# A change to a kernel

A Trainium2 kernel in raw Bass. Each change is traced through the code before it is run; then its result is given, and at the end why.

## The inputs

From the reference program:

~~~python
kernel_name = 'mk_gps_d1_gnn_r8_4f2f99'
~~~

The reference program's inputs, by name, type and shape:

~~~text
x: float32 [12500, 256]
src: int32 [200000]
dst: int32 [200000]
edge_weight: float32 [200000]
L0_gnn_W: float32 [256, 256]
L0_gnn_b: float32 [256]
L0_mix_Wq: float32 [256, 256]
L0_mix_Wkv: float32 [512, 256]
L0_mix_Wproj: float32 [256, 256]
L0_mix_bproj: float32 [256]
L0_ffn_Wg: float32 [256, 8]
L0_ffn_bg: float32 [8]
L0_ffn_bias: float32 [8]
L0_ffn_W1: float32 [8, 256, 512]
L0_ffn_b1: float32 [8, 512]
L0_ffn_W2: float32 [8, 512, 256]
L0_ffn_b2: float32 [8, 256]
~~~

## The kernel

This version passes the check below. Parts that the changes do not touch are left out, as marked.

~~~python
from contextlib import ExitStack
from concourse.bass import DynSlice
class Steps:
    def __init__(self, eng, sem):
        self.eng, self.sem, self.base, self.count = eng, sem, 0, 0
    def done(self, instruction):
        instruction.then_inc(self.sem, 1)
        self.count += 1
    def settle(self):
        self.eng.wait_ge(self.sem, self.base + self.count)
    def mark(self):
        return self.base + self.count
    def reach(self, mark):
        self.eng.wait_ge(self.sem, mark)
    def enter(self, turn, per_turn):
        self.before, self.per_turn = self.count, per_turn
        self.base, self.count = turn * per_turn + self.before, 0
    def leave(self, turns):
        assert self.count == self.per_turn, (self.count, self.per_turn)
        self.base, self.count = 0, self.before + turns * self.per_turn
def load_offsets(eng, name, row, first, count, top):
# ... lines 22 to 27 stand in the diff
    from concourse import mybir
    F32, BF16, I32 = mybir.dt.float32, mybir.dt.bfloat16, mybir.dt.int32
    ALU, ACT, AX = mybir.AluOpType, mybir.ActivationFunctionType, mybir.AxisListType.X
    ds = bass.ds
    Offset = bass.IndirectOffsetOnAxis
    P = 128
    N, C = x.shape
    E = src.shape[0]
    KC = C // P
    NB = -(-N // P)
    LAST = N - (NB - 1) * P
    PAIRS = NB // 2
    HEADS, HD = 8, 32
    EXPERTS, _, HID = ffn_W1.shape
    KH = HID // P
    EPS = 1e-5
    NG = -(-E // P)
    GC = 21
    K = -(-NG // GC)
# ... lines 47 to 53 left out
    STEP = 3
    M = K // STEP
    GS = STEP * GC
    CG = GC * P
    R = 32
    G8 = 8
    PER = R // G8
    SLOTS = P * R
    PIECES = 4
# ... lines 63 to 75 stand in the diff
    XGROUPS = -(-NB // XG)
    assert MIX_TURN + 1 + PAIRS < TURNS_G and 2 * PAIRS == NB and MIX_TURN % 2 and RING == 2 * SETS
# ... lines 78 to 81 left out
    HALF_PAIRS = [TURNS_1 * TURN, (TURNS - TURNS_1) * TURN]
    HALF_BEGIN = [0, HALF_PAIRS[0]]
    NBX = 2 * max(HALF_PAIRS)
    CR = C + 4
# ... lines 86 to 93 left out
    h_table = nc.dram_tensor("h_table", (NB * P, C), F32, kind="Internal").ap()
# ... lines 95 to 99 left out
    with ExitStack() as whole:
        def sem(name):
            return whole.enter_context(nc.semaphore(name))
        def sb(name, shape, dtype, scope=whole):
            return scope.enter_context(nc.sbuf_tensor(name, shape, dtype))
        ident = sb("ident", [P, P], F32)
        tri = sb("tri", [P, P], BF16)
        ones_bf = sb("ones_bf", [P, P], BF16)
        row_mean = sb("row_mean", [P, NB, 2], F32)
        rstd = sb("rstd", [P, NB], F32)
        stats = sb("stats", [P, TB, 6], F32)
# ... lines 111 to 117 stand in the diff
        block_g = sb("block_g", [P, NCOL, 2], BF16, sorting)
        counts = sb("counts", [P, K, GC, 2], F32, sorting)
        place_f = sb("place_f", [P, K, GC, 2], F32, sorting)
# ... lines 121 to 129 left out
        tiles_i = sb("tiles_i", [P, 1], I32, sorting)
        dest_i = sb("dest_i", [P, K, PER], I32, sorting)
        dest_f = sb("dest_f", [P, STEP, PER], F32, sorting)
        slot_group = sb("slot_group", [P, STEP, PER], F32, sorting)
# ... lines 134 to 140 stand in the diff
        iota_b = sb("iota_b", [P, NB], BF16, sorting)
# ... lines 142 to 173 left out
        acc = sb("acc", [P, NB, CR], F32)
        acc_flat = acc[:, :, :].rearrange("p b c -> p (b c)")
        LENT = NB // 7 - 3
# ... lines 177 to 191 stand in the diff
        row_ok = sb("row_ok", [P, 2, P], F32, early)
        bias_row = sb("bias_row", [P, C], F32, early)
        message = sb("message", [P, SETS, SET, C], F32, early)
# ... lines 195 to 212 left out
        select = sb("select", [P, 2, SET, P], F32, early)
# ... lines 214 to 248 left out
        bank = [whole.enter_context(nc.psum_tensor(f"bank{i}", [P, 512], F32)) for i in range(8)]
# ... lines 250 to 252 left out
        s_dve = sem("s_dve")
# ... lines 254 to 275 left out
        s_tables = sem("s_tables")
# ... lines 277 to 290 left out
        s_back_psum = sem("s_back_psum")
# ... lines 292 to 299 stand in the diff
        s_std = sem("s_std")
# ... lines 301 to 310 left out
        s_v_psum = sem("s_v_psum")
# ... lines 312 to 317 left out
        s_q_psum = sem("s_q_psum")
        s_q_split = sem("s_q_split")
        s_q = sem("s_q")
        s_den = sem("s_den")
# ... lines 322 to 328 stand in the diff
        s_agg = sem("s_agg")
# ... lines 330 to 367 left out
        PARTS = [(0, 1), (1, 5), (5, 9), (9, RSEG)]
# ... lines 369 to 386 left out
        BANK_BATCHES = 512 // (2 * GS)
        @block.sync
        def _(sp):
# ... lines 390 to 416 left out
            for h in range(G8):
                wide = lists[h * LIST:h * LIST + TC * P // G8, :].rearrange("(p t) c -> p (t c)", p=P)
                sp.dma_start(wide.rearrange("p (n c) -> p n c", c=2 * C),
                             zeros_list[:, 0:C].bitcast(BF16).unsqueeze(1).to_broadcast([P, TC * PIECES // (2 * C), 2 * C])).then_inc(s_zeroed, 16)
# ... lines 421 to 439 left out
            for slot in range(4):
                sp.wait_ge(s_xt_out[slot], STORED[slot])
# ... lines 442 to 451 stand in the diff
                    sp.dma_start(w_nat[:, 2:6, :], mix_Wkv.rearrange("(a p) c -> p a c", p=P)).then_inc(s_wload, 16)
                    sp.dma_start(w_nat[:, 6:8, :], mix_Wproj.rearrange("(a p) c -> p a c", p=P)).then_inc(s_wload, 16)
# ... lines 454 to 463 stand in the diff
                             xt_dram[ds(pair, 1), :, :].rearrange("a p n -> p (a n)")).then_inc(s_xt_in[half], 16)
            bring_xt(PAIRS - 1, 0)
            bring_xt(0, 1)
            def bring_x(i, half):
                pair = i * 2 + (half - MIX_TURN - 1)
                if isinstance(pair, int) and pair == PAIRS - 1:
                    sp.wait_ge(s_mix, pair - 1)
                    load_last_pair(sp, x_in[:, half, :, :], s_x_in[half])
                else:
# ... lines 473 to 506 stand in the diff
                if turn < TURNS - 1:
# ... lines 508 to 536 left out
            def load_unit(half, unit, u, slot, first=False):
# ... lines 538 to 540 left out
                sp.dma_start(fx[:, slot, :, :], x_units[half][ds(unit, 1), :, :, :].rearrange("a p j c -> p (a j) c")).then_inc(s_fx[slot], 16)
# ... lines 542 to 558 left out
        def _(pool):
# ... lines 560 to 565 left out
            for half in range(2):
                pool.iota(blank_rows[:, half, :, C:C + 1], [[P, 2], [0, 1]], base=2 * P * HALF_BEGIN[1 - half], channel_multiplier=1,
                          allow_small_or_imprecise_dtypes=True)
# ... lines 569 to 572 left out
            pool.iota(slot_group[:, :, :], [[0, STEP], [1, PER]], base=0, channel_multiplier=PER,
                      allow_small_or_imprecise_dtypes=True)
            steps.done(pool.iota(spill_at[:, :, :], [[0, -(-K // 4)], [SLOTS // G8, 4]], base=TC * P // G8, channel_multiplier=0,
                                 allow_small_or_imprecise_dtypes=True))
            steps.done(pool.memset(is_block[:, :], 1.0))
            pool.memset(eps_col[:, :], EPS)
# ... lines 579 to 584 stand in the diff
            pool.affine_select(out=spill_at[:, :, :], in_=spill_at[:, :, :], pattern=[[0, -(-K // 4)], [0, 4]], compare_op=ALU.is_ge,
                               fill=0.0, base=-NB, channel_multiplier=1)
            pool.affine_select(out=is_block[:, :], in_=is_block[:, :], pattern=[[0, 1]], compare_op=ALU.is_ge,
# ... lines 588 to 598 left out
            pool.affine_select(out=diff_f[:, :], in_=ident[:, :], pattern=[[-1, P]], compare_op=ALU.not_equal,
                               fill=-1.0, base=1, channel_multiplier=1).then_inc(s_const, 1)
            def pass_gate():
                pool.sem_inc(s_passed, 1)
            pool.wait_ge(s_zeroed, 16 * G8)
            for c in range(K):
# ... lines 605 to 607 left out
                for i in range(PER):
                    pool.indirect_dma_start(
                        out=lists, out_offset=Offset(ap=dest_i[:, c, i:i + 1], axis=0),
                        in_=placed[:, c % 4, i * G8 * PIECES:(i + 1) * G8 * PIECES], in_offset=None).then_inc(s_listed[c % 4], 16)
            for i in range(4):
                pool.wait_ge(s_listed[i], LISTED[i])
# ... lines 614 to 624 stand in the diff
            steps.settle()
            pool.affine_select(out=row_ok[:, 1, :], in_=row_ok[:, 1, :], pattern=[[0, P]], compare_op=ALU.is_ge,
                               fill=0.0, base=LAST - 1, channel_multiplier=-1)
# ... lines 628 to 634 left out
            pool.engine_nop().then_inc(s_late, 1)
            pool.wait_ge(s_first_w, 48)
# ... lines 637 to 663 stand in the diff
            pool.iota(table[:, :, C + KH:C + KH + 1], [[1, EXPERTS], [0, 1]], base=-EXPERTS, channel_multiplier=0,
                      allow_small_or_imprecise_dtypes=True)
            pool.iota(iota_x[:, :], [[1, 1]], base=0, channel_multiplier=1,
                      allow_small_or_imprecise_dtypes=True).then_inc(s_const, 1)
# ... lines 668 to 671 left out
            pool.affine_select(out=last_ok[:, :], in_=last_ok[:, :], pattern=[[0, 1]], compare_op=ALU.is_ge,
                               fill=0.0, base=LAST - 1, channel_multiplier=-1).then_inc(s_const, 1)
# ... lines 674 to 678 left out
            def send(half, i):
                b, k = 2 * HALF_BEGIN[half] + i // 2, i % 2
                pool.indirect_dma_start(
                    out=x_sorted[half], out_offset=Offset(ap=token_pos[:, b, k:k + 1], axis=0),
                    in_=acc[:, b, :], in_offset=None).then_inc(s_sent[half], 16)
            def add_unit(u, slot, ring):
# ... lines 685 to 688 left out
                for j in range(2):
                    pool.indirect_dma_start(
                        out=out, out_offset=Offset(ap=row_of[:, ring, j:j + 1], axis=0),
                        in_=fy[:, slot, j, :], in_offset=None, compute_op=ALU.add).then_inc(s_y_out, 16)
# ... lines 693 to 717 left out
        def _(act):
# ... lines 719 to 725 left out
            def row_stats(j):
                first, n = XG * j, min(XG, NB - XG * j)
                act.wait_ge(s_x_group[j % 3], 16 * (j // 3 + 1) if j < XGROUPS - 1 else 16 * (j // 3 + 3))
                rows_of = x_buf[:, j % 3 * 4:j % 3 * 4 + 4, :].rearrange("p g (u c) -> p (g u) c", u=2)
# ... lines 730 to 769 left out
            for i in range(TURNED):
                act.wait_ge(s_turned, i + 1)
                ps = bank[7 - 2 * (i % 2)]
# ... lines 773 to 835 left out
            def copy_weights():
                for i in range(4):
                    act.wait_ge(s_wt_psum, i + 1)
                    ps = bank[i][:, :].rearrange("p (k a n) -> p k a n", k=KC, a=2)
                    into = [w_cat[:, :, 2 * C:3 * C], w_cat[:, :, 0:C], w_cat[:, :, C:2 * C], wp_t[:, :, :]][i]
                    act.activation(into.rearrange("p k (a n) -> p k a n", a=2), ps, ACT.Copy).then_inc(s_wt, 1)
            def fill_acc(piece):
                act.activation(acc[:, 7 * piece:7 * piece + 7, 0:C], bias_row[:, :].unsqueeze(1).to_broadcast([P, 7, C]),
                               ACT.Copy).then_inc(s_acc_made, 1)
            join(0)
            for seg in range(RSEG):
                if seg + 1 < RSEG:
# ... lines 848 to 859 left out
            def split_k(unit, first=False):
# ... lines 861 to 865 left out
                act.wait_ge(s_v_psum, unit + 1)
                if not first:
                    act.wait_ge(s_ctx, unit)
                made = bank[5][:, :].rearrange("p (u h c) -> p u h c", u=2, h=KC)
                if first:
                    act.activation(v_sb[:, 0, :, 0:P], made[:, 0, :, :], ACT.Copy)
                    act.activation(v_sb[:, 1, :, 0:P], made[:, 1, :, :], ACT.Identity, scale=row_ok[:, 1, 0:1]).then_inc(s_v, 1)
                else:
                    act.activation(v_sb[:, :, :, 0:P], made, ACT.Copy).then_inc(s_v, 1)
# ... lines 875 to 878 left out
            def split_q(g, first=False):
                act.wait_ge(s_q_psum, g + 1)
                if first:
                    act.wait_ge(s_k, PAIRS)
# ... lines 883 to 910 left out
            def softmax_exp(half):
                act.wait_ge(s_route, half * 2 + 1)
                blocks = slice(HALF_BEGIN[half] * 2, (HALF_BEGIN[half] + HALF_PAIRS[half]) * 2)
# ... lines 914 to 945 left out
        def _(pe):
# ... lines 947 to 994 left out
            def look(m):
# ... lines 996 to 1000 left out
                for c in range(STEP):
                    pe.wait_ge(s_hot_t, m * STEP + c + 1)
                    for g in range(GC):
                        at = 4 * (c * GC + g)
# ... lines 1005 to 1008 left out
                for i in range(STEP * PER):
                    c, u = i // PER, i % PER
                    at = C + 3 * i
# ... lines 1012 to 1026 left out
            def transpose_rows(g):
# ... lines 1028 to 1030 left out
                for k in range(KC):
                    for u in range(2):
                        at = u * C + k * P
# ... lines 1034 to 1036 left out
            def project(g):
# ... lines 1038 to 1040 left out
                for u in range(2):
                    for k in range(KC):
                        at = (k * 2 + u) * P
# ... lines 1044 to 1046 left out
            pe.wait_ge(s_tables, 4)
# ... lines 1048 to 1063 left out
            pe.wait_ge(s_xt, PAIRS)
            pe.wait_ge(s_h_read, PAIRS)
            pe.wait_ge(s_late, 1)
            def join(seg):
                pe.wait_ge(s_read_back[seg % 2], 16 * (seg // 2 + 1))
                if seg >= 2:
                    pe.wait_ge(s_joined, seg - 1)
                for h in range(G8):
# ... lines 1072 to 1084 stand in the diff
                        for a in range(2):
                            last = nc.tensor.transpose(bank[i][:, (k * 2 + a) * P:(k * 2 + a + 1) * P],
# ... lines 1087 to 1089 left out
            for seg in range(RSEG):
                if seg + 1 < RSEG:
                    join(seg + 1)
# ... lines 1093 to 1098 stand in the diff
                    last = nc.tensor.matmul(bank[4 + seg % 2][:, c * P:(c + 1) * P], joined[:, seg % 2, :, c],
                                            ident_bf[:, :], start=True, stop=True)
                last.then_inc(s_back_psum, 1)
# ... lines 1102 to 1118 stand in the diff
                    for k in range(KC):
                        last = nc.tensor.matmul(ps[:, u * C:(u + 1) * C], xt_in[:, half, k, u * P:(u + 1) * P],
                                                w_cat[:, k, cols:cols + C], start=(k == 0), stop=(k == KC - 1))
                last.then_inc(signal, 1)
            def context(first=False):
                for u in range(2):
                    for h in range(KC):
                        at, k_cols = h * (P + 1), act_kq[:, u * C + h * P:u * C + (h + 1) * P]
# ... lines 1127 to 1336 left out
        def _(dve):
# ... lines 1338 to 1343 left out
            bits_1, source, target, weight = flat(bits), flat(src_i), flat(dst_i), flat(w_in)
# ... lines 1345 to 1349 left out
            V.engine_nop().then_inc(s_block, 1)
            dve.wait_ge(s_const, 3)
# ... lines 1352 to 1358 stand in the diff
                    if d > 3:
# ... lines 1360 to 1388 left out
                V.scalar_tensor_tensor(word_2, bits_1, 1 << 14, source, ALU.bitwise_or, ALU.bitwise_or).then_inc(s_words, 1)
            other = ranks_and_words()
            for b in range(M):
# ... lines 1392 to 1394 left out
                V.tensor_tensor(onehot[:, b % 2, :, :].rearrange("p g (n u) -> p g n u", u=2),
                                block_g[:, b * GS:(b + 1) * GS, :].unsqueeze(2).to_broadcast([P, GS, NB // 2, 2]),
                                iota_b[:, :].rearrange("p (n u) -> p n u", u=2).unsqueeze(1).to_broadcast([P, GS, NB // 2, 2]),
                                ALU.is_equal).then_inc(s_hots, 1)
# ... lines 1399 to 1414 left out
            V.tensor_tensor(row_shift[:, :], row_neg[:, :], row_scale[:, :], ALU.mult).then_inc(s_row_scale, 1)
# ... lines 1416 to 1424 left out
            here, step, turn = run, 1, 0
            while step < K:
                there = run_n[:, 1 + turn % 2, :]
                steps.done(V.tensor_copy(there[:, 0:step], here[:, 0:step]))
# ... lines 1429 to 1441 stand in the diff
            steps.done(V.tensor_copy(run_f[:, 1, :], run_i[:, 1, :]))
# ... lines 1443 to 1451 left out
            steps.done(V.tensor_tensor(jump_bf[:, :, 2], run_f[:, 8, :], run_f[:, 1, :], ALU.mult))
            V.scalar_tensor_tensor(run_f[:, 4, :], run_f[:, 8, :], 1.0 / LIST, run_i[:, 3, :], ALU.mult, ALU.mult).then_inc(s_tables, 1)
# ... lines 1454 to 1461 stand in the diff
            steps.done(V.scalar_tensor_tensor(run_f[:, 7, :], run_f[:, 2, :], tiles_f[:, 1:2], run_f[:, 5, :],
                                              ALU.add, ALU.subtract))
            steps.settle()
            V.scalar_tensor_tensor(run_f[:, 7, :], run_f[:, 7, :], is_block[:, :], spill_at[:, :, :].rearrange("p a b -> p (a b)")[:, 0:K],
                                   ALU.mult, ALU.add).then_inc(s_tables, 1)
# ... lines 1467 to 1489 left out
            low = place_bf[:, :, :, :, :].rearrange("p k g h c -> p (k g h) c")
# ... lines 1491 to 1493 left out
            V.engine_nop().then_inc(s_tables, 1)
            pairs_q = iota_q[:, :].rearrange("p (n u) -> p n u", u=2).unsqueeze(1)
            def find_rows(c):
                dve.wait_ge(s_rows[c % STEP], 16 * (c // STEP + 1))
                V.tensor_scalar(hot_t[0:NB, c % STEP, :].rearrange("p (n j) -> p n j", n=3), rows[0:NB, c % STEP, :, 0:CG // 3], row_no[0:NB, :], None,
                                ALU.is_equal).then_inc(s_hot_t, 1)
            def find_third(c, n):
                if n == 0:
                    dve.wait_ge(s_rows[c % STEP], 16 * (c // STEP + 1))
                made = V.tensor_scalar(hot_t[0:NB, c % STEP, n * CG // 3:(n + 1) * CG // 3], rows[0:NB, c % STEP, n, 0:CG // 3], row_no[0:NB, :], None,
# ... lines 1504 to 1511 left out
            def found_step(m, ahead):
# ... lines 1513 to 1519 left out
                at = steps.mark()
# ... lines 1521 to 1528 left out
                at = steps.mark()
# ... lines 1530 to 1538 left out
            WORD_STEPS = 512 // (2 * GS)
# ... lines 1540 to 1544 left out
            def hot_words(c, hot_r_made, between):
# ... lines 1546 to 1555 left out
                at = c // STEP % WORD_STEPS * GS + i * GC
                words = bank[7][:, 2 * at:2 * (at + GC)].rearrange("p (g w) -> p g w", w=2)
                V.tensor_tensor(hot_w[:, i, :, :, :], hot_r[:, mine, :].unsqueeze(3).to_broadcast([P, GC, R, 2]),
                                words.unsqueeze(2).to_broadcast([P, GC, R, 2]), ALU.mult).then_inc(s_hot_w, 1)
# ... lines 1560 to 1565 left out
            for m in range(M):
# ... lines 1567 to 1572 left out
                made = steps.mark()
# ... lines 1574 to 1576 left out
                for c in range(STEP):
# ... lines 1578 to 1584 stand in the diff
                    dve.wait_ge(s_records, nth)
# ... lines 1586 to 1592 stand in the diff
                steps.settle()
                steps.done(V.tensor_scalar(fa, w2_i, (1 << 13) - 1, 3, ALU.bitwise_and, ALU.logical_shift_left))
# ... lines 1595 to 1601 left out
                steps.done(V.tensor_scalar(fa, records[:, part, 2].bitcast(F32), 0.0, lane[:, 0:1], ALU.is_equal, ALU.mult))
# ... lines 1603 to 1613 stand in the diff
                steps.settle()
# ... lines 1615 to 1618 left out
                V.tensor_copy(row_mean[:, ds(first_block, TB), :], turn_stats[:, :, :]).then_inc(s_var, 1)
# ... lines 1620 to 1637 left out
            dve.wait_ge(s_late, 3)
# ... lines 1639 to 1648 stand in the diff
                    ps = bank[(slot % 2) * 2 + j // 2][:, (j % 2) * C:(j % 2 + 1) * C]
                    added = V.tensor_tensor(to, to, ps, ALU.add)
                    if j < SET - 1:
                        steps.done(added)
                        steps.settle()
# ... lines 1654 to 1665 stand in the diff
                    add_set((slot - 1) % RING, blocks)
# ... lines 1667 to 1690 left out
            for slot in plain_turn(MIX_TURN // 2, 1):
                if slot == 0:
                    dve.wait_ge(s_ctx, PAIRS)
                    for h in range(KC):
                        at = h * (P + 1)
# ... lines 1696 to 1698 left out
                    V.engine_nop().then_inc(s_mixw, 1)
# ... lines 1700 to 1705 left out
            def add_mix(g, k):
                pair = acc[:, ds(g * 2, 2), 0:C]
                dve.wait_ge(s_mix, g + 1)
                dve.wait_ge(s_added, k)
                V.tensor_tensor(pair, pair, bank[6][:, :].rearrange("p (u c) -> p u c", u=2), ALU.add).then_inc(s_mix_added, 1)
                dve.wait_ge(s_mix_added, g + 1)
            def mix_turn(i, half, first=False):
                g = i * 2 + (half - MIX_TURN - 1)
                for slot in plain_turn(i, half):
# ... lines 1715 to 1721 left out
                    elif slot == 3:
# ... lines 1723 to 1727 left out
                        V.tensor_tensor(act_kq[:, :], act_kq[:, :], relu_kq[:, :], ALU.mult).then_inc(s_qn, 1)
            B1 = MIX_TURN // 2 + 1
# ... lines 1730 to 1739 left out
            for slot in plain_turn(end // 2, end % 2):
                if slot == 0:
                    add_mix(PAIRS - 1, end * SETS)
            for k in range((end + 1) * SETS, TSETS):
# ... lines 1744 to 1750 stand in the diff
            def read_logits(turn, half):
# ... lines 1752 to 1776 left out
            def route_half(half):
# ... lines 1778 to 1827 left out
                here, there, step = carry_a, carry_b, 1
                while step < nb:
# ... lines 1830 to 1832 left out
                    here, there, step = there, here, 2 * step
# ... lines 1834 to 1946 left out
~~~

## The check

Each version is built for the chip and then run in the instruction-level simulator with its race detector on. The run must end, and the outputs must be finite and agree with the reference within bounds. A version can fail by a data race, a semaphore race, a deadlock, NaN or inf, wrong values, a read of memory that it has not written, or a refusal by the build. The simulator fills memory that was never written with NaN and refuses most reads of bytes that still belong to an earlier tile. The race detector takes semaphore waits and drains, with what follows from them, as order. Queue order serves between TensorE's matmuls and transposes, except in the row-tile case below; on another engine it does not order a compute instruction's write after an earlier compute instruction's read, whatever the distance. It also counts as data races, when nothing orders them, two engines on one PSUM bank and 32-partition quadrant, reads included; two matmuls from different row tiles of one tiling mode into one bank and quadrant; and two Pool instructions in which different Q7 cores both read or both write the same 16 partitions, the cores being counted from each operand's start partition. A wait on an engine's compute instruction covers its earlier compute instructions. Most reads of SBUF or PSUM bytes last written under another tensor's name are refused, padding included.

## Change 1, to the kernel above

~~~diff
--- before.py
+++ after.py
@@ -22,6 +22,11 @@
     registers = name if isinstance(name, list) else [eng.alloc_register(f"{name}{i}") for i in range(count)]
     eng.load(registers, row[0:1, first:first + count] if isinstance(first, int) else row[0:1, DynSlice(first, count)])
     return [eng.snap(r, min_val=0, max_val=top) for r in registers]
+def load_counts(eng, registers, held, row, first, count, low, op_max):
+    eng.load(registers, row[0:1, first:first + count] if isinstance(first, int) else row[0:1, DynSlice(first, count)])
+    for r, h in zip(registers, held):
+        eng.reg_alu(h, r, low, op_max)
+    return held
 def gps_layer(nc, x, src, dst, edge_weight, gnn_W, gnn_b, mix_Wq, mix_Wkv, mix_Wproj, mix_bproj,
               ffn_Wg, ffn_bg, ffn_bias, ffn_W1, ffn_b1, ffn_W2, ffn_b2, out):
     import concourse.bass as bass
@@ -63,13 +68,17 @@
     PAD = 1 << 14
     assert NB * 2 * (G8 - 1) + CG <= SLOTS and K % STEP == 0 and NCOL >= NGP and M % 5 == 0 and TAIL_REST
     SET, SETS, RING = 4, 4, 8
-    TT = -(-((NG * P + NB * (P - 1)) // P) // SET) * SET
-    RSEG = -(-TT // P)
+    UNIT, KEYS = 16, 8
+    DENSE = -(-((E + NB * UNIT) // UNIT) // (P // UNIT))
+    GATHERS = -(-(DENSE + 1) // SET) * SET
+    GSETS = GATHERS // SET
+    TT = -(-(DENSE + NB - 1) // SET) * SET
+    RSEG = -(-GATHERS // P)
     TC = RSEG * P
     LIST = 1 << (TC * P // G8 + SLOTS // G8 - 1).bit_length()
     PART_MAX = 4
     TSETS = TT // SET
-    assert (TSETS // SETS + 1) * SETS * SET <= TC and TSETS % SETS
+    assert TSETS % SETS and P // UNIT <= KEYS and UNIT % G8 == 0 and KEYS * P << 3 <= 1 << 13 and GSETS <= TT <= 4 * 512
     TURNS_G = TSETS // SETS
     MIX_TURN = PAIRS
     XG = 8
@@ -111,7 +120,10 @@
         turn_stats = sb("turn_stats", [P, TB, 2], F32)
         turn_mark = sb("turn_mark", [P, 1], F32)
         eps_col = sb("eps_col", [P, 1], F32)
-        tiles_f = sb("tiles_f", [P, 4], F32)
+        tiles_f = sb("tiles_f", [P, 8], F32)
+        units_i = sb("units_i", [P, 3], I32)
+        tri_f = sb("tri_f", [P, P], F32)
+        both_sums = sb("both_sums", [P, P], BF16)
         sorting = ExitStack()
         record_0 = sb("record_0", [P, NCOL, 2], I32, sorting)
         rank_g = sb("rank_g", [P, NCOL], BF16, sorting)
@@ -134,7 +146,6 @@
         placed = sb("placed", [P, 4, P], BF16, sorting)
         blank_rows = sb("blank_rows", [P, 2, 2, CR], F32, sorting)
         zeros_list = sb("zeros_list", [P, C], F32, sorting)
-        tri_f = sb("tri_f", [P, P], F32, sorting)
         diff_f = sb("diff_f", [P, P], F32, sorting)
         ident_s = sb("ident_s", [P, P], BF16, sorting)
         half_mask = sb("half_mask", [P, 2], BF16, sorting)
@@ -177,15 +188,17 @@
         lent = acc_flat[:, 7 * LENT * CR:NB * CR]
         w_nat = lent[:, 0:8 * C].rearrange("p (a c) -> p a c", c=C)
         bias_in = lent[:, 8 * C:10 * C].rearrange("p (a c) -> p a c", c=C)
-        iota_tile = lent[:, 10 * C:10 * C + TC]
-        past_tile = lent[:, 10 * C + TC:10 * C + TC + TC // 2].bitcast(BF16)
-        assert 10 * C + TC + TC // 2 <= 21 * CR
+        iota_tile = lent[:, 10 * C:10 * C + TT]
+        past_tile = lent[:, 10 * C + TT:10 * C + TT + TT // 2].bitcast(BF16)
+        past_set = lent[:, 10 * C + TT + TT // 2:10 * C + TT + TT // 2 + GSETS // 2].bitcast(BF16)
+        assert 10 * C + TT + TT // 2 + GSETS // 2 <= 21 * CR and GSETS % 2 == 0
         early = ExitStack()
-        iota_n = sb("iota_n", [P, P], F32, early)
+        iota_n = sb("iota_n", [P, KEYS * P], F32, early)
         ident_bf = sb("ident_bf", [P, P], BF16, early)
         records = sb("records", [P, TC, 3], I32, early)
-        tile_row = sb("tile_row", [1, TC], I32, early)
-        gather_stage = sb("gather_stage", [P, RING, SET, 3], I32, early)
+        rows_of = sb("rows_of", [P, 2 * TT], I32, early)
+        acc_row, key_row, record_row, message_row = (rows_of[i:i + 1, 0:TT] for i in (0, 32, 64, 96))
+        need_row, free_row = rows_of[64:65, TT:2 * TT], rows_of[96:97, TT:TT + GSETS]
         w_cat = sb("w_cat", [P, KC, 3 * C], F32, early)
         wp_t = sb("wp_t", [P, KC, C], F32, early)
         head_mask = sb("head_mask", [P, P], F32, early)
@@ -292,8 +305,12 @@
         s_back_out = sem("s_back_out")
         s_records = sem("s_records")
         s_past = sem("s_past")
+        s_shared = sem("s_shared")
+        s_shared_psum = sem("s_shared_psum")
         s_tile_psum = sem("s_tile_psum")
         s_tile_row = sem("s_tile_row")
+        s_set_psum = sem("s_set_psum")
+        s_free_row = sem("s_free_row")
         s_wt_psum = sem("s_wt_psum")
         s_wt = sem("s_wt")
         s_var = sem("s_var")
@@ -322,7 +339,6 @@
         s_qn = sem("s_qn")
         s_mix = sem("s_mix")
         s_mix_added = sem("s_mix_added")
-        s_list = [sem(f"s_list{i}") for i in range(2)]
         s_message = [sem(f"s_message{i}") for i in range(SETS)]
         s_acc_made = sem("s_acc_made")
         s_select = sem("s_select")
@@ -442,10 +458,6 @@
                 sp.wait_ge(s_h_out[slot], STORED[slot])
             sp.dma_start(bias_in[:, 0, :], gnn_b.partition_broadcast(P)).then_inc(s_first_w, 16)
             sp.dma_start(bias_in[:, 1, :], mix_bproj.partition_broadcast(P)).then_inc(s_first_w, 16)
-            def stage_list(turn, half):
-                first_tile = turn * SETS * SET if isinstance(turn, int) else sp.snap(turn * (SETS * SET))
-                sp.dma_start(gather_stage[:, half * SETS:(half + 1) * SETS, :, :].rearrange("p s j w -> p (s j) w"),
-                             records[:, ds(first_tile, SETS * SET), :]).then_inc(s_list[half], 16)
             for seg in range(RSEG):
                 if seg == 2:
                     sp.dma_start(w_nat[:, 0:2, :], mix_Wq.rearrange("(a p) c -> p a c", p=P)).then_inc(s_wload, 16)
@@ -454,10 +466,6 @@
                 if seg >= 2:
                     sp.wait_ge(s_join_psum, seg - 1)
                 bring_list(seg)
-                if seg == 3:
-                    sp.wait_ge(s_records, 1)
-                    for half in range(2):
-                        stage_list(half, half)
             sp.wait_ge(s_records, len(PARTS))
             def bring_xt(pair, half):
                 sp.dma_start(xt_in[:, half, :, :].rearrange("p k n -> p (k n)"),
@@ -473,34 +481,26 @@
                     if not isinstance(pair, int):
                         sp.wait_ge(s_mix, pair - 1)
                     sp.dma_start(x_in[:, half, :, :], x_pairs[ds(pair, 1), :, :, :].rearrange("a p u c -> p (a u) c")).then_inc(s_x_in[half], 16)
-            def stage_turn(i, half, free=None, need=None, pair=None):
-                if pair is not None:
-                    sp.wait_ge(free, need)
-                    bring_xt(pair, half)
-                sp.wait_ge(s_agg, i * RING + (half * SETS + SETS - RING))
-                stage_list(i * 2 + half, half)
             def stage_context(i, half):
-                stage_turn(i, half, s_v_psum, i * 2 + (half - 1), i * 2 + (half - 1))
+                sp.wait_ge(s_v_psum, i * 2 + (half - 1))
+                bring_xt(i * 2 + (half - 1), half)
             def stage_mix(i, half):
-                stage_turn(i, half, s_q_psum, i * 2 + (half - MIX_TURN - 2), i * 2 + (half - MIX_TURN - 1))
+                sp.wait_ge(s_q_psum, i * 2 + (half - MIX_TURN - 2))
+                bring_xt(i * 2 + (half - MIX_TURN - 1), half)
                 bring_x(i, half)
             with sp.Fori(1, MIX_TURN // 2) as i:
                 for half in range(2):
                     stage_context(i, half)
             stage_context(MIX_TURN // 2, 0)
-            stage_turn(MIX_TURN // 2, 1)
             B1 = MIX_TURN // 2 + 1
             for half in range(2):
-                stage_turn(B1, half, s_v_psum, PAIRS, half)
+                sp.wait_ge(s_v_psum, PAIRS)
+                bring_xt(half, half)
                 bring_x(B1, half)
             with sp.Fori(B1 + 1, MIX_TURN) as i:
                 for half in range(2):
                     stage_mix(i, half)
             stage_mix(MIX_TURN, 0)
-            for t in range(MIX_TURN + 1 + PAIRS, TURNS_G):
-                stage_turn(t // 2, t % 2)
-            sp.wait_ge(s_agg, TURNS_G * SETS + SETS - RING)
-            stage_list(TURNS_G, TURNS_G % 2)
             sp.wait_ge(s_added, TSETS)
             def keep(turn):
                 first, end = turn * TB, turn * TB + TB
@@ -579,6 +579,7 @@
             pool.memset(counts[:, :, :, :], 0.0)
             steps.done(pool.memset(half_mask[:, :], 1.0))
             steps.done(pool.memset(ones_bf[:, :], 1.0))
+            pool.memset(both_sums[:, :], 1.0)
             steps.done(pool.memset(ident[:, :], 0.0))
             steps.done(pool.memset(tri_f[:, :], 1.0))
             steps.settle()
@@ -614,11 +615,11 @@
             for slot in range(4):
                 pool.wait_ge(s_xt_out[slot], STORED[slot])
                 pool.wait_ge(s_h_out[slot], STORED[slot])
-            pool.iota(iota_tile[:, :], [[1, TC]], base=0, channel_multiplier=0, allow_small_or_imprecise_dtypes=True)
+            pool.iota(iota_tile[:, :], [[1, TT]], base=0, channel_multiplier=0, allow_small_or_imprecise_dtypes=True)
             steps.done(pool.tensor_copy(ident_bf[:, :], ident[:, :]))
             steps.settle()
             pool.engine_nop().then_inc(s_late, 1)
-            pool.iota(iota_n[:, :], [[1, P]], base=0, channel_multiplier=0, allow_small_or_imprecise_dtypes=True)
+            pool.iota(iota_n[:, :], [[1, KEYS * P]], base=0, channel_multiplier=0, allow_small_or_imprecise_dtypes=True)
             pool.iota(lane[:, :], [[1, 1]], base=0, channel_multiplier=1, allow_small_or_imprecise_dtypes=True)
             steps.done(pool.memset(head_mask[:, :], 1.0))
             steps.done(pool.memset(row_ok[:, :, :], 1.0))
@@ -637,27 +638,26 @@
             steps.done(pool.tensor_tensor(bias_row[:, :], bias_in[:, 0, :], bias_in[:, 1, :], ALU.add))
             steps.settle()
             pool.engine_nop().then_inc(s_late, 1)
-            def gather_set(slot):
+            def gather_set(k):
                 pass_gate()
                 for j in range(SET):
                     pool.indirect_dma_start(
-                        out=message[:, slot % SETS, j, :], out_offset=None, in_=h_table,
-                        in_offset=Offset(ap=gather_stage[:, slot, j, 0:1], axis=0)).then_inc(s_message[slot % SETS], 16)
-            for slot in range(RING):
-                pool.wait_ge(s_list[slot // SETS], 16)
-                if slot >= SETS:
-                    pool.wait_ge(s_agg, slot - SETS + 1)
-                gather_set(slot)
-            with pool.Fori(1, TSETS // RING) as i:
-                for slot in range(RING):
-                    pool.wait_ge(s_list[slot // SETS], i * 16 + 16)
-                    pool.wait_ge(s_agg, i * RING + (slot - SETS + 1))
-                    gather_set(slot)
-            for slot in range(TSETS % RING):
-                k = TSETS // RING * RING + slot
-                pool.wait_ge(s_list[slot // SETS], TSETS // RING * 16 + 16)
-                pool.wait_ge(s_agg, k - SETS + 1)
-                gather_set(slot)
+                        out=message[:, k % SETS, j, :], out_offset=None, in_=h_table,
+                        in_offset=Offset(ap=records[:, k * SET + j, 0:1], axis=0)).then_inc(s_message[k % SETS], 16)
+            free_registers = [pool.alloc_register(f"free{i}") for i in range(8)]
+            free_held = [pool.alloc_register(f"free_held{i}") for i in range(8)]
+            part_ends = [b * P // SET for _, b in PARTS]
+            for k in range(GSETS):
+                if k == 0 or k in part_ends:
+                    pool.wait_ge(s_records, 1 + sum(k >= b for b in part_ends))
+                if k == SETS:
+                    pool.wait_ge(s_free_row, 1)
+                if k >= SETS:
+                    if (k - SETS) % 8 == 0:
+                        n = min(8, GSETS - k)
+                        free_from = load_counts(pool, free_registers[0:n], free_held[0:n], free_row, k, n, 1, ALU.max)
+                    pool.wait_ge(s_agg, free_from[(k - SETS) % 8])
+                gather_set(k)
             pool.wait_ge(s_added, TSETS)
             pool.iota(iota_e[:, 0, :], [[1, EXPERTS]], base=0, channel_multiplier=0, allow_small_or_imprecise_dtypes=True)
             pool.iota(iota_e[:, 1, :], [[1, EXPERTS]], base=-EXPERTS, channel_multiplier=0, allow_small_or_imprecise_dtypes=True)
@@ -1072,13 +1072,16 @@
                     last = nc.tensor.matmul(bank[6 + seg % 2][:, :], ident_bf[:, :], read_back[:, seg % 2, h, :],
                                             start=(h == 0), stop=(h == G8 - 1))
                 last.then_inc(s_join_psum, 1)
+            pe.wait_ge(s_shared, 1)
+            nc.tensor.matmul(bank[0][:, 0:1], tri_f[:, :], tiles_f[:, 4:5], start=True, stop=True).then_inc(s_shared_psum, 1)
             pe.wait_ge(s_past, 1)
-            for i in range(-(-TC // 512)):
-                n = min(512, TC - 512 * i)
-                nc.tensor.matmul(bank[i][0:1, 0:n], ones_bf[0:NB, 0:1], past_tile[0:NB, 512 * i:512 * i + n],
+            nc.tensor.matmul(bank[5][:, 0:GSETS], both_sums[0:NB, :], past_set[0:NB, :], start=True, stop=True).then_inc(s_set_psum, 1)
+            for i in range(-(-TT // 512)):
+                n = min(512, TT - 512 * i)
+                nc.tensor.matmul(bank[i][:, 0:n], both_sums[0:NB, :], past_tile[0:NB, 512 * i:512 * i + n],
                                  start=True, stop=True).then_inc(s_tile_psum, 1)
             def turn_weights():
-                pe.wait_ge(s_tile_row, -(-TC // 512))
+                pe.wait_ge(s_tile_row, 1)
                 pe.wait_ge(s_wload, 16 * 3)
                 for i in range(4):
                     for k in range(KC):
@@ -1093,6 +1096,8 @@
                 if seg == 5:
                     turn_weights()
                 pe.wait_ge(s_joined, seg + 1)
+                if seg == 1:
+                    pe.wait_ge(s_free_row, 1)
                 if seg >= 2:
                     pe.wait_ge(s_back_out, seg - 1)
                 for c in range(PIECES):
@@ -1102,17 +1107,22 @@
             pe.wait_ge(s_back_out, RSEG)
             pe.wait_ge(s_late, 2)
             pe.wait_ge(s_wt, 4)
+            message_flat = message[:, :, :, :].rearrange("p s j c -> p (s j c)")
+            message_registers = [pe.alloc_register(f"message{j}") for j in range(SET)]
+            need_registers = [pe.alloc_register(f"need{j}") for j in range(SETS)]
+            need_held = [pe.alloc_register(f"need_held{j}") for j in range(SETS)]
+            pe.wait_ge(s_tile_row, 2)
             def aggregate(k, slot, first=False):
+                at = load_offsets(pe, message_registers, message_row, k * SET, SET, (SETS * SET - 1) * C)
+                need = load_counts(pe, need_registers, need_held, need_row, k * SETS, SETS, 16 * SET, ALU.max)
+                for j in range(SETS):
+                    pe.wait_ge(s_message[j], need[j])
                 pe.wait_ge(s_select, k + 1)
-                if first:
-                    pe.wait_ge(s_message[slot % SETS], slot // SETS * 64 + 64)
-                else:
-                    pe.wait_ge(s_message[slot % SETS], (k - slot % SETS) * 16 + 64)
                 if not (first and slot < 2):
                     pe.wait_ge(s_added, k - 1)
                 for j in range(SET):
                     ps = bank[(slot % 2) * 2 + j // 2][:, (j % 2) * C:(j % 2 + 1) * C]
-                    last = nc.tensor.matmul(ps, select[:, slot % 2, j, :], message[:, slot % SETS, j, :], start=True, stop=True)
+                    last = nc.tensor.matmul(ps, select[:, slot % 2, j, :], message_flat[:, ds(at[j], C)], start=True, stop=True)
                 last.then_inc(s_agg, 1)
             def project_kv(half, ps, cols, signal):
                 for u in range(2):
@@ -1352,7 +1362,7 @@
             def ranks_and_words():
                 H = P // 2
                 steps.done(V.memset(flat(rank_a), 0.0))
-                steps.done(V.tensor_scalar(bits_1, source, P - 1, 3, ALU.bitwise_and, ALU.logical_shift_left))
+                steps.done(V.tensor_scalar(bits_1, source, KEYS * P - 1, 3, ALU.bitwise_and, ALU.logical_shift_left))
                 steps.settle()
                 added, made = {}, {}
                 def compare(d):
@@ -1429,13 +1439,13 @@
                 steps.done(V.tensor_tensor(there[:, step:K], here[:, step:K], here[:, 0:K - step], ALU.add))
                 steps.settle()
                 here, step, turn = there, 2 * step, turn + 1
-            steps.done(V.tensor_scalar(tiles_i[:, :], here[:, K - 1:K], float(P - 1), None, ALU.add))
+            steps.done(V.tensor_scalar(tiles_i[:, :], here[:, K - 1:K], float(UNIT - 1), None, ALU.add))
             steps.done(V.tensor_tensor(run_f[:, 0, :], here, run, ALU.subtract))
             steps.settle()
-            steps.done(V.tensor_single_scalar(tiles_i[:, :], tiles_i[:, :], 7, ALU.logical_shift_right))
+            steps.done(V.tensor_single_scalar(tiles_i[:, :], tiles_i[:, :], 4, ALU.logical_shift_right))
             steps.done(V.tensor_copy(run_i[:, 0, :], run_f[:, 0, :]))
             steps.settle()
-            V.tensor_copy(tiles_f[:, 0:1], tiles_i[:, :]).then_inc(s_tables, 1)
+            V.tensor_scalar(tiles_f[:, 0:1], tiles_i[:, :], 1.0, None, ALU.max).then_inc(s_tables, 1)
             steps.done(V.tensor_single_scalar(run_i[:, 1, :], run_i[:, 0, :], G8 - 1, ALU.bitwise_and))
             steps.done(V.tensor_single_scalar(run_i[:, 2, :], run_i[:, 0, :], 3, ALU.logical_shift_right))
             steps.settle()
@@ -1454,8 +1464,8 @@
             steps.settle()
             steps.done(V.tensor_scalar(jump_bf[:, :, 3], jump_bf[:, :, 2], -1.0, None, ALU.mult))
             dve.wait_ge(s_table_psum, 1)
-            steps.done(V.tensor_scalar(tiles_f[:, 1:2], bank[0][:, 0:1], float(P // G8), None, ALU.mult))
-            steps.done(V.tensor_tensor(tiles_f[:, 2:3], bank[0][:, 0:1], tiles_f[:, 0:1], ALU.add))
+            steps.done(V.tensor_scalar(tiles_f[:, 1:2], bank[0][:, 0:1], float(UNIT // G8), None, ALU.mult))
+            steps.done(V.tensor_copy(tiles_f[:, 2:3], bank[0][:, 0:1]))
             dve.wait_ge(s_table_psum, 2)
             steps.done(V.tensor_copy(run_f[:, 5, :], bank[1][:, 0:K]))
             steps.settle()
@@ -1578,7 +1588,54 @@
                     between(2 * c)
                     hot_words(m * STEP + c, made, between)
             dve.wait_ge(s_late, 2)
-            V.tensor_scalar(past_tile[:, :], iota_tile[:, :], tiles_f[:, 2:3], None, ALU.is_ge).then_inc(s_past, 1)
+            steps.done(V.tensor_copy(units_i[:, 0:1], tiles_f[:, 2:3]))
+            steps.settle()
+            steps.done(V.tensor_single_scalar(units_i[:, 1:2], units_i[:, 0:1], P // UNIT - 1, ALU.bitwise_and))
+            steps.done(V.tensor_single_scalar(units_i[:, 2:3], units_i[:, 0:1], 3, ALU.logical_shift_right))
+            steps.settle()
+            steps.done(V.tensor_scalar(tiles_f[:, 4:5], units_i[:, 1:2], 1.0, None, ALU.min))
+            steps.done(V.tensor_copy(tiles_f[:, 5:6], units_i[:, 2:3]))
+            steps.settle()
+            steps.done(V.tensor_scalar(tiles_f[:, 6:7], tiles_f[:, 5:6], 1.0 / SET, float(SETS - 1), ALU.mult, ALU.add))
+            V.tensor_copy(both_sums[:, P // 2:P], tiles_f[:, 4:5].to_broadcast([P, P // 2])).then_inc(s_shared, 1)
+            steps.settle()
+            steps.done(V.tensor_scalar(past_set[:, :], iota_tile[:, 0:GSETS], tiles_f[:, 6:7], None, ALU.is_gt))
+            dve.wait_ge(s_shared_psum, 1)
+            steps.done(V.scalar_tensor_tensor(tiles_f[:, 7:8], bank[0][:, 0:1], tiles_f[:, 4:5], tiles_f[:, 5:6], ALU.add, ALU.add))
+            steps.settle()
+            V.tensor_scalar(past_tile[:, :], iota_tile[:, :], tiles_f[:, 7:8], None, ALU.is_ge).then_inc(s_past, 1)
+            dve.wait_ge(s_set_psum, 1)
+            steps.done(V.tensor_scalar(free_row, bank[5][96:97, 0:GSETS], float(SET - 1), None, ALU.add))
+            steps.settle()
+            steps.done(V.tensor_single_scalar(free_row, free_row, 2, ALU.logical_shift_right))
+            steps.settle()
+            V.scalar_tensor_tensor(free_row, free_row, float(1 - SETS), iota_tile[96:97, 0:GSETS], ALU.add, ALU.add).then_inc(s_free_row, 1)
+            def product_rows():
+                for i in range(-(-TT // 512)):
+                    cols = slice(512 * i, min(512 * i + 512, TT))
+                    n = cols.stop - cols.start
+                    dve.wait_ge(s_tile_psum, i + 1)
+                    steps.done(V.tensor_scalar(acc_row[:, cols], bank[i][0:1, 0:n], -1.0, float(CR), ALU.add, ALU.mult))
+                    steps.done(V.tensor_scalar(key_row[:, cols], bank[i][32:33, 0:n], -1.0, None, ALU.add))
+                    steps.done(V.tensor_tensor(iota_tile[64:128, cols], iota_tile[64:128, cols], bank[i][64:128, 0:n], ALU.subtract))
+                steps.settle()
+                V.engine_nop().then_inc(s_tile_row, 1)
+                steps.done(V.tensor_scalar(iota_tile[64:128, :], iota_tile[64:128, :], float(DENSE), None, ALU.min))
+                steps.done(V.tensor_scalar(key_row, key_row, KEYS - 1, 7, ALU.bitwise_and, ALU.logical_shift_left))
+                steps.settle()
+                steps.done(V.tensor_scalar(record_row, iota_tile[64:65, :], 3.0, None, ALU.mult))
+                steps.done(V.tensor_copy(message_row, iota_tile[96:97, :]))
+                tile_of = iota_tile[64:65, :].rearrange("a (s j) -> a s j", j=SET)[:, :, SET - 1]
+                needs = need_row.rearrange("a (s j) -> a s j", j=SETS)
+                for j in range(SETS):
+                    steps.done(V.tensor_scalar(needs[:, :, j], tile_of, float(SET * (SETS - j)), None, ALU.add))
+                steps.settle()
+                steps.done(V.tensor_scalar(message_row, message_row, SET * SETS - 1, 8, ALU.bitwise_and, ALU.logical_shift_left))
+                steps.done(V.tensor_single_scalar(need_row, need_row, 4, ALU.logical_shift_right))
+                steps.settle()
+                steps.done(V.tensor_scalar(need_row, need_row, 1.0, float(16 * SET), ALU.max, ALU.mult))
+                steps.settle()
+                V.engine_nop().then_inc(s_tile_row, 1)
             for nth, (a, b) in enumerate(PARTS):
                 dve.wait_ge(s_back_out, b)
                 if nth:
@@ -1586,7 +1643,7 @@
                 part = slice(a * P, b * P)
                 w1_i, w2_i, fa, fb = found[:, part, 0], found[:, part, 1], found_a[:, 0:(b - a) * P], found_b[:, 0:(b - a) * P]
                 steps.done(V.tensor_single_scalar(records[:, part, 0], w1_i, (1 << 14) - 1, ALU.bitwise_and))
-                steps.done(V.tensor_scalar(fa, w1_i, 19, P - 1, ALU.logical_shift_right, ALU.bitwise_and))
+                steps.done(V.tensor_scalar(fa, w1_i, 19, KEYS * P - 1, ALU.logical_shift_right, ALU.bitwise_and))
                 steps.done(V.tensor_scalar(fb, w1_i, 16, 7, ALU.logical_shift_right, ALU.bitwise_and))
                 steps.settle()
                 steps.done(V.tensor_copy(records[:, part, 1].bitcast(F32), fa))
@@ -1603,11 +1660,7 @@
                 steps.settle()
                 V.tensor_tensor(records[:, part, 0], records[:, part, 0], fa, ALU.max).then_inc(s_records, 1)
                 if nth == 0:
-                    for i in range(-(-TC // 512)):
-                        n = min(512, TC - 512 * i)
-                        dve.wait_ge(s_tile_psum, i + 1)
-                        V.tensor_scalar(tile_row[:, 512 * i:512 * i + n], bank[i][0:1, 0:n], float(NB - 1), float(CR),
-                                        ALU.min, ALU.mult).then_inc(s_tile_row, 1)
+                    product_rows()
             def block_stats(first_block, j):
                 steps.done(V.bn_stats(stats[:, j, :], acc[:, first_block + j, 0:C]))
             def gather_stats(first_block):
@@ -1639,10 +1692,13 @@
             dve.wait_ge(s_acc_made, NB // 7)
             steps.done(V.memset(v_sb[:, :, :, P:P + 2], 1.0))
             steps.settle()
-            dve.wait_ge(s_tile_row, -(-TC // 512))
-            def select_tile(slot, j):
-                return V.tensor_scalar(select[:, slot % 2, j, :], iota_n[:, :], gather_stage[:, slot, j, 1:2].bitcast(F32),
-                                       gather_stage[:, slot, j, 2:3].bitcast(F32), ALU.is_equal, ALU.mult)
+            dve.wait_ge(s_records, len(PARTS))
+            records_f = records[:, :, :].rearrange("p t w -> p (t w)").bitcast(F32)
+            key_registers = [dve.alloc_register(f"key{j}") for j in range(SET)]
+            record_registers = [dve.alloc_register(f"record{j}") for j in range(SET)]
+            def select_tile(slot, j, key, record):
+                return V.tensor_scalar(select[:, slot % 2, j, :], iota_n[:, ds(key, P)], records_f[:, ds(record + 1, 1)],
+                                       records_f[:, ds(record + 2, 1)], ALU.is_equal, ALU.mult)
             def add_set(slot, blocks):
                 for j in range(SET):
                     to = acc_flat[:, ds(blocks[j], C)]
@@ -1654,12 +1710,13 @@
                 added.then_inc(s_added, 1)
             block_registers = [dve.alloc_register(f"block{j}") for j in range(SET)]
             def set_turn(k, slot, i, first=False):
-                dve.wait_ge(s_list[slot // SETS], i * 16 + 16)
+                keys = load_offsets(dve, key_registers, key_row, k * SET, SET, (KEYS - 1) * P)
+                places = load_offsets(dve, record_registers, record_row, k * SET, SET, DENSE * 3)
                 for j in range(SET):
-                    made = select_tile(slot, j)
+                    made = select_tile(slot, j, keys[j], places[j])
                 made.then_inc(s_select, 1)
                 if not first:
-                    blocks = load_offsets(dve, block_registers, tile_row, k * SET - SET, SET, (NB - 1) * CR)
+                    blocks = load_offsets(dve, block_registers, acc_row, k * SET - SET, SET, (NB - 1) * CR)
                     if not (isinstance(k, int) and k == 1):
                         dve.wait_ge(s_added, k - 1)
                     dve.wait_ge(s_agg, k)
@@ -1744,7 +1801,7 @@
                 set_turn(k, k % RING, k // RING)
             dve.wait_ge(s_added, TSETS - 1)
             dve.wait_ge(s_agg, TSETS)
-            add_set((TSETS - 1) % 2, load_offsets(dve, block_registers, tile_row, TT - SET, SET, (NB - 1) * CR))
+            add_set((TSETS - 1) % 2, load_offsets(dve, block_registers, acc_row, TT - SET, SET, (NB - 1) * CR))
             dve.wait_ge(s_added, TSETS)
             def invert_turn(turn):
                 invert_std(turn + 2, turn * TB, TB, newton_turn[:, :])
~~~

### Trace

1. The hunks, in the diff's order.
- `load_counts` is new: register loads plus `reg_alu` max.
- Constants: UNIT 16, KEYS 8, DENSE, GATHERS, GSETS; TT and RSEG are redefined.
- `tiles_f` grows to 8 columns; `units_i` and `both_sums` are new; `tri_f` leaves the `sorting` scope.
- `iota_tile` and `past_tile` become TT wide, and `past_set` joins them in `lent`, which is part of `acc`.
- `iota_n` is 1024 wide; `rows_of` replaces `tile_row`; `gather_stage` goes.
- Semaphores `s_shared`, `s_shared_psum`, `s_set_psum` and `s_free_row` are added, `s_list` is removed.
- SP loses list staging and its `s_agg` waits. Pool gathers GSETS dense sets straight from `records`.
- PE gets matmuls into banks 0, 5 and 0..3, waits held in registers, and dynamic message offsets.
- DVE gets a wider key, unit counts, set and tile starts, `product_rows`, and dynamic `select_tile`.

2. Sizes. NB is even, PAIRS is odd and NB*14+2688 <= 4096, so NB=98 fits with 7-block pieces. K=75 satisfies K%3 and M%5. TURNS_G > 99 and the old `lent` bound leave about E=200000, NG=1563. These values are inferred from the asserts. DENSE=1575, GATHERS=1576, GSETS=394, TT=1672, TSETS=418, RSEG=13, TC=1664. The `lent` use is 2560+1672+836+197=5265 <= 5460. TSETS%4=2, TURNS_G=104 and KEYS*P<<3=8192 meet their asserts.

3. Space. `early` changes by +3584 (`iota_n`), +13376 (`rows_of`), -6656 and -384, about 9.9 KB per partition. The total cannot be formed because many allocations are left out.

4. Do product starts come out right? A block with start unit s has tile s>>3, and is shared when s&7 is nonzero. Its start product is tile + shared blocks before it + its own flag, which is `bank[0] + tiles_f[4] + tiles_f[5]`. Example: block 0 has 5 units, block 1 starts at unit 5; it shares tile 0 and starts at product 1. Blocks have at least one unit through `ALU.max`, so a tile holds at most 8 consecutive blocks and keys block&7 are distinct. The exclusive sense of `tri_f` follows from the old `bank[0]+tiles_f[0]` being the end.

5. Rows. `both_sums` columns 0..63 are ones and 64..127 are the shared flags, so bank rows 0 and 32 hold block+1, and rows 64 and 96 hold the shared count. Block 97 gives 97*260, inside `acc`. Tile is product minus shared count, clipped to 1575 < 1664. Operands keep partitions 0, 32, 64 or 96 on both sides, and one input at most is PSUM, as the Trainium skill's PSUM page requires.

6. Could the new waits deadlock? need[j] is (T+4*(4-j))>>4 times 64, with minimum 64. T=3 gives 64 for all four slots; sets 0..3 have no `s_agg` wait. Middle trip: T=163, last set 40, gives 11*64 for slot 0 and 10*64 for the others. Gather set k waits for (k-3)+((x+3)>>2) aggregates. Four successive products span at most four tiles, so a set needing gather g has its first product at tile >= 4g-3, above 4(g-3). The gather is therefore released by earlier aggregates. At k=393 the value is at most 390+25=415 < 418. No cycle.

7. Do two sets share a message semaphore in flight? Set c+4 starts after the aggregate that consumed set c, and that aggregate waited for its full count. Repeated waits on the same value were met before. `s_records` waits fall at k=0, 32, 160 and 288, in step with PARTS.

8. PSUM order. DVE reads bank 0 column 0, settles, then raises `s_past`, and only then does PE overwrite bank 0. The read of bank 5 settles before `s_free_row`, and PE waits for it at `seg == 1`, before bank[4 + 1]. Banks 0..3 are read and settled before the first `s_tile_row` increment, which `turn_weights` awaits.

9. Who else uses the bytes of `iota_tile`? It lies in `lent`, at columns 2560..4231 of `lent`; pieces 12 and 13 cover 1820..3639 and 3640..5459. ACT writes those through `fill_acc(piece)`: `acc[:, 7 * piece:7 * piece + 7, 0:C]`. In the old code the last read of `iota_tile` was the `past_tile` instruction; PE then reached `s_wt_psum` by way of `s_tile_row` at its full count, and `copy_weights` waits on `s_wt_psum`. That chain ordered ACT behind both reads.

10. Does that chain still cover the last access? `product_rows` does `V.engine_nop().then_inc(s_tile_row, 1)` and afterwards writes `iota_tile[64:128, :]` with the min against DENSE, then reads it for `record_row`, `message_row` and four `needs` columns. Only the second increment follows those. `turn_weights` now has `pe.wait_ge(s_tile_row, 1)`. The wait for 2 stands after the back loop, in front of `aggregate`, and nothing from there precedes the fill: DVE itself waits `s_acc_made` for NB//7 before its set turns.

11. Could another line close it? Candidates back from DVE are `s_records` and `s_tile_row`. Printed waits on `s_records` are on SP, Pool and DVE; SP's wait at `seg == 3` is removed. Besides `s_tile_row`, PE's loop waits are `s_joined`, `s_back_out`, `s_read_back`, `s_wload` and `s_free_row`, none of which follows the second half of `product_rows`. ACT's lines around the `join` loop are left out. They are untouched, so they cannot wait for the old full count of 4 on `s_tile_row`, which now ends at 2. In the old code ACT needed no wait on `s_records` for these bytes. Being many segments apart in time is not an order. The suspicion stays open and points at a race between ACT's fill and DVE on `iota_tile`.

12. Remaining DVE hazards. The free-row instruction reads `iota_tile[96:97]`; later `steps.settle()` calls in part 0 cover it before `product_rows` writes. `select[k%2]` is rewritten after the previous turn waited `s_agg >= k-1`. Repeated blocks within a set are separated by `settle` in `add_set`.

13. SP. `stage_context(1, 0)` waits `s_v_psum >= 1` and brings pair 1; at B1 the wait is for PAIRS. The dropped `s_agg` waits protected only `gather_stage`. `bring_x` keeps its `s_mix` wait.

14. Weighing. The arithmetic, the gather pacing and the PSUM reuse hold. Register-valued waits and the SBUF total cannot be settled from the printed lines. The strongest defect is the weakened `s_tile_row` wait: DVE still uses `iota_tile` in `lent` while ACT may already fill `acc` there. The forecast is a data race, less than certain because ACT's loop lines are unseen.

Verdict before the run: it fails with a data race (chance of passing: 37 in 100).

### Result

The version failed with a data race.

~~~text
RaceCondition: Single-core race (core 0)
WRITE(acc) without proper synchronization with prior op READ(acc) which is DVE instruction #914, but this WRITE is only synchronized with DVE instructions through #911.
Prior Instruction I-23668 : DVE TensorScalarPtr wait:S[s_dve]>=554 out=[dt.int32@rows_of_set+214016:[[3344, 1], [1, 1672]]] in=[dt.float32@acc_set+1653300:[[25480, 1], [1, 1672]], 3] op0=AluOpType.mult reverse0=False op1=AluOpType.bypass reverse1=False apply_transpose=False is_tensor_scalar_addr=False is_scalar_tensor_tensor=False is_tensor_tensor_scan=False negate_second_output=False  update:S[s_dve]++1
Current Instruction I-10278 : ACT Activation out=[dt.float32@acc_set+21840:[[25480, 128], [260, 7], [1, 256]]] in=[dt.float32@bias_row_set:[[256, 128], [0, 7], [1, 256]], 0, 1, 0] func=ActivationFunctionType.Copy  update:S[s_acc_made]++1
~~~

## Trying a fix

Steps 9 to 11 found this fault. DVE #914 is the `record_row` read of `iota_tile`; the ACT write at `acc_set+21840` is `fill_acc(12)`, likely synchronized through the first `s_tile_row` nop, #911. The repair makes `turn_weights` wait for 2, restoring the old full-count order.

~~~diff
--- before.py
+++ after.py
@@ -1082,5 +1082,5 @@
                                  start=True, stop=True).then_inc(s_tile_psum, 1)
             def turn_weights():
-                pe.wait_ge(s_tile_row, 1)
+                pe.wait_ge(s_tile_row, 2)
                 pe.wait_ge(s_wload, 16 * 3)
                 for i in range(4):
~~~

The second increment follows the settled uses of `iota_tile`, so `s_wt_psum` carries them to ACT before pieces 12 and 13 are filled. Between the two increments `product_rows` waits only on DVE's own steps, so PE's stronger wait should close no cycle. No space or count changes. The remaining risk is a fault the race hid, in the register-held waits, the dynamic offsets or the aggregation, which the run had not fully exercised. Chance of passing: 73 in 100.

The patched version passed the check.

The run confirms that the full `s_tile_row` count in `turn_weights` orders ACT's fill behind the uses of `iota_tile`; it was not run on a chip. The patch cures the fault and gives up the overlap of PE's work, from the weight transposes on, with the second half of `product_rows`. ACT could instead wait for the count just before the first piece in `lent`. That the order reaches the fill rests on left-out ACT lines, as the forecast did not say.

## Why change 1 failed

Before the change the last reader of `iota_tile` was the `past_tile` instruction, and the chain from `s_tile_row` through `s_wt_psum` covered it. The change writes and reads `iota_tile` again after the first increment of `s_tile_row`, the only one that `turn_weights` waited for. The deciding rule: the Trainium skill's architecture page says that engines synchronize only through semaphores, and the check takes only semaphore waits and drains as order between them. A chip could therefore overwrite the tile numbers with bias values; not run.

The trace in hindsight. The forecast was right. Steps 9 to 11 decided it, and they hold. The message's shapes also confirm NB = 98 (25480 / 260) and TT = 1672, which step 2 had inferred. Step 11 rested on ACT lines that are left out; the message settles that no wait there closed the gap. The pass of the patched version shows that the SBUF total, the register-held waits and the gather pacing, which step 14 partly left open, are accepted by this check.

To carry over. When new work uses a borrowed buffer after a semaphore increment that used to follow its last use, follow that semaphore to the engine that overwrites the bytes, and check that the count waited for includes the new last access, or that another wait orders it.
